# A change to a kernel

A Trainium2 kernel in raw Bass for eight cores. Each change is traced through the code before it is run; then its result is given, and at the end why.

## The inputs

From the reference program:

~~~python
kernel_name = 'mk_seq_postln_d1_jaxref_2048_fbcebd'
def setup_inputs(seed: int = 0):
    np.random.seed(seed)
    _w = jnp.asarray
    def _L0_attn_setup():
        import jax, jax.numpy as jnp
        import numpy as np
        D_MODEL = 2048
        N_HEADS = 16
        HEAD_DIM = D_MODEL // N_HEADS
        NEG_BIG = -1e+30
        key = jax.random.key(seed)
        ks = jax.random.split(key, 9)
        B, T = (2, 2048)
        s_in = 1.0 / np.sqrt(D_MODEL)
        s_hd = 1.0 / np.sqrt(D_MODEL)
        return {'q_input': jax.random.normal(ks[0], (B, T, D_MODEL), dtype=jnp.float32), 'Wq': jax.random.normal(ks[1], (D_MODEL, D_MODEL), dtype=jnp.float32) * s_in, 'bq': jnp.zeros((D_MODEL,), dtype=jnp.float32), 'Wk': jax.random.normal(ks[2], (HEAD_DIM, D_MODEL), dtype=jnp.float32) * s_in, 'bk': jnp.zeros((HEAD_DIM,), dtype=jnp.float32), 'Wv': jax.random.normal(ks[3], (HEAD_DIM, D_MODEL), dtype=jnp.float32) * s_in, 'bv': jnp.zeros((HEAD_DIM,), dtype=jnp.float32), 'Wo': jax.random.normal(ks[4], (D_MODEL, D_MODEL), dtype=jnp.float32) * s_hd, 'bo': jnp.zeros((D_MODEL,), dtype=jnp.float32)}
    _L0_attn_in = _L0_attn_setup()
    def _L0_ffn_setup():
        import jax, jax.numpy as jnp
        import numpy as np
        B, S, D, H = (4, 2048, 2048, 8192)
        def fwht(x):
            orig_shape = x.shape
            n = orig_shape[-1]
            x = x.reshape(-1, n)
            h = 1
            while h < n:
                xb = x.reshape(-1, n // (2 * h), 2, h)
                a = xb[:, :, 0, :]
                b = xb[:, :, 1, :]
                x = jnp.stack([a + b, a - b], axis=2).reshape(-1, n)
                h *= 2
            scale = jnp.asarray(1.0 / np.sqrt(n), dtype=x.dtype)
            return (x * scale).reshape(orig_shape)
        key = jax.random.key(seed)
        kx, k1, k2, k3 = jax.random.split(key, 4)
        x = jax.random.normal(kx, (B, S, D), dtype=jnp.float32)
        W1 = jax.random.normal(k1, (H, D), dtype=jnp.float32) * (1.0 / np.sqrt(D))
        W2 = jax.random.normal(k2, (D, H), dtype=jnp.float32) * (1.0 / np.sqrt(H))
        W3 = jax.random.normal(k3, (H, D), dtype=jnp.float32) * (1.0 / np.sqrt(D))
        return {'x': x, 'W1': W1, 'W2': W2, 'W3': W3}
    _L0_ffn_in = _L0_ffn_setup()
    _d = {
        "L0_attn_q_input": _L0_attn_in["q_input"],
        "L0_attn_Wq": _L0_attn_in["Wq"],
        "L0_attn_bq": _L0_attn_in["bq"],
        "L0_attn_Wk": _L0_attn_in["Wk"],
        "L0_attn_bk": _L0_attn_in["bk"],
        "L0_attn_Wv": _L0_attn_in["Wv"],
        "L0_attn_bv": _L0_attn_in["bv"],
        "L0_attn_Wo": _L0_attn_in["Wo"],
        "L0_attn_bo": _L0_attn_in["bo"],
        "L0_ffn_W1": _L0_ffn_in["W1"],
        "L0_ffn_W2": _L0_ffn_in["W2"],
        "L0_ffn_W3": _L0_ffn_in["W3"],
    }
    _x0 = _d["L0_attn_q_input"]
    _d["L0_attn_q_input"] = jax.random.normal(jax.random.fold_in(jax.random.key(seed), 1), (2, 4096, 2048), dtype=_x0.dtype)
    del _x0
    return _d
~~~

## The kernel

This version passes the check below. Parts that the changes do not touch are left out, as marked.

~~~python
import contextlib
import numpy as np
import ml_dtypes
import concourse.bass as bass
import concourse.mybir as mybir
from concourse.bass_utils import run_bass_kernel_spmd
F32 = mybir.dt.float32
BF16 = mybir.dt.bfloat16
U8 = mybir.dt.uint8
AF = mybir.ActivationFunctionType
AX = mybir.AxisListType
B, T, D, HN, HD, HF = 2, 4096, 2048, 16, 128, 8192
DC = D // 128
J = 8
NG = 4
SC = float(1.0 / np.sqrt(128.0))
FW = float(1.0 / np.sqrt(8192.0))
NEG = -1.0e30
EPS_LN = 1.0e-5
def build_program():
    nc = bass.Bass("TRN2", target_bir_lowering=False)
    XBT = nc.dram_tensor("XBT", [D, T], BF16, kind="ExternalInput")
    XTOWN = nc.dram_tensor("XTOWN", [128, DC * 1024], BF16, kind="ExternalInput")
    XOWN = nc.dram_tensor("XOWN", [1024, D], F32, kind="ExternalInput")
    WQS = nc.dram_tensor("WQS", [4, 128, 16 * 512], BF16, kind="ExternalInput")
    WKS = nc.dram_tensor("WKS", [128, DC * 128], BF16, kind="ExternalInput")
    WVS = nc.dram_tensor("WVS", [128, DC * 128], BF16, kind="ExternalInput")
    WOS = nc.dram_tensor("WOS", [4, 128, 16 * 512], BF16, kind="ExternalInput")
    W1S = nc.dram_tensor("W1S", [64, 128, DC * 128], BF16, kind="ExternalInput")
    W3S = nc.dram_tensor("W3S", [64, 128, DC * 128], BF16, kind="ExternalInput")
    W2T = nc.dram_tensor("W2T", [HF, D], BF16, kind="ExternalInput")
    BQC = nc.dram_tensor("BQC", [128, 16], F32, kind="ExternalInput")
    BKC = nc.dram_tensor("BKC", [128, 1], F32, kind="ExternalInput")
    BVC = nc.dram_tensor("BVC", [128, 1], F32, kind="ExternalInput")
    BOR = nc.dram_tensor("BOR", [1, D], F32, kind="ExternalInput")
    CONSTI = nc.dram_tensor("CONSTI", [128, 448], BF16, kind="ExternalInput")
    MASKI = nc.dram_tensor("MASKI", [128, 2048], F32, kind="ExternalInput")
    EPSI = nc.dram_tensor("EPSI", [128, 2], F32, kind="ExternalInput")
    OUT = nc.dram_tensor("OUT", [J, 128, D], F32, kind="ExternalOutput")
    W2P = nc.dram_tensor("W2P", [2, 64, 128, 1024], BF16)
    X1S = nc.dram_tensor("X1S", [J, 128, D], F32)
    stack = contextlib.ExitStack()
    with stack:
        ent = stack.enter_context
        def sem(name):
            return ent(nc.semaphore(name))
        GA = ent(nc.sbuf_tensor("GA", [128, 196608], U8))
        CB = ent(nc.sbuf_tensor("CB", [128, 448], BF16))
        BQ = ent(nc.sbuf_tensor("BQ", [128, 16], F32))
        BK = ent(nc.sbuf_tensor("BK", [128, 1], F32))
        BV = ent(nc.sbuf_tensor("BV", [128, 1], F32))
        BO2 = ent(nc.sbuf_tensor("BO2", [1, 2 * D], BF16))
        RR = ent(nc.sbuf_tensor("RR", [1, 1024], F32))
        RB2 = ent(nc.sbuf_tensor("RB2", [1, 1024], BF16))
        LNS = ent(nc.sbuf_tensor("LNS", [128, 64], F32))
        EPSB = ent(nc.sbuf_tensor("EPSB", [128, 2], F32))
        pb = [ent(nc.psum_tensor("pb%d" % i, [128, 512], F32)) for i in range(8)]
        dCB = sem("dCB")
        dMask = sem("dMask")
        dBQ = sem("dBQ")
        dEPS = sem("dEPS")
# ... lines 62 to 71 left out
        dP0in = [sem("dP0in%d" % i) for i in range(2)]
        dP0out = [sem("dP0out%d" % i) for i in range(2)]
        dWO = [sem("dWO%d" % i) for i in range(2)]
        dSpill = [sem("dSpill%d" % i) for i in range(2)]
        dW1 = [sem("dW1%d" % i) for i in range(2)]
        dW3 = [sem("dW3%d" % i) for i in range(2)]
        dW2 = [sem("dW2%d" % i) for i in range(4)]
        dX1 = [sem("dX1%d" % i) for i in range(2)]
        dOUT = [sem("dOUT%d" % i) for i in range(2)]
        tK = sem("tK")
        tV = sem("tV")
        tVT = sem("tVT")
        tP0 = sem("tP0")
        tQ = sem("tQ")
        tQK = sem("tQK")
        tRS = sem("tRS")
        tRB = sem("tRB")
        tO = sem("tO")
        tXT = sem("tXT")
        tG = sem("tG")
        tL = sem("tL")
        tH = sem("tH")
        tDtau = sem("tDtau")
        tDend = sem("tDend")
        vBOd = sem("vBOd")
        vBOc = sem("vBOc")
        vP0 = sem("vP0")
        vMask = sem("vMask")
        vPair = sem("vPair")
# ... lines 101 to 105 left out
        vAggr = sem("vAggr")
        vMR = sem("vMR")
        vNB = sem("vNB")
        vXC = sem("vXC")
        vHM = sem("vHM")
        vD = sem("vD")
        sK = sem("sK")
        sV = sem("sV")
        sVT = sem("sVT")
        sP0 = sem("sP0")
        sQ = sem("sQ")
        sE = sem("sE")
        sLn = sem("sLn")
        sRs = sem("sRs")
        sNM = sem("sNM")
        sXC = sem("sXC")
        sXT = sem("sXT")
        sSil = sem("sSil")
        sHid = sem("sHid")
        block = ent(nc.Block())
        GB = GA.bitcast(BF16)
        GF = GA.bitcast(F32)
        def vb(off, n):
            return GB[:, off // 2: off // 2 + n]
        def vf(off, n):
            return GF[:, off // 4: off // 4 + n]
        O_R = 0
        O_XTB = 0
        O_WQ = 0
        O_HID = 0
        O_KT = 65536
        O_VP = 73728
        O_MASK = 81920
        O_PB = 90112
        O_RECB = 98304
        O_VT = 102400
        O_P0 = 104448
        O_S1 = 104448
        O_KSQ = 120832
        O_B = 131072
        O_C = 163840
        R = vf(O_R, J * D)
# ... lines 148 to 153 left out
        qT = vb(O_B, DC * 1024)
        woB = [vb(O_B + i * 16384, 8192) for i in range(2)]
        x1T = vb(O_B, DC * 1024)
        S1g = vf(O_B, 4 * D)
        xTown = vb(O_C, DC * 1024)
        attnT = vb(O_C, DC * 1024)
        hid = vb(O_HID, 64 * 1024)
        S1 = [vf(O_S1 + i * 8192, 2048) for i in range(2)]
        p0_wi = [vb(O_P0 + k * 4096, 2048) for k in range(2)]
        p0_st = [vb(O_P0 + 8192 + k * 4096, 2048) for k in range(2)]
        wkB = vb(O_B, 2048)
        wvB = vb(O_B + 4096, 2048)
        xtb = [vb(O_XTB + i * 16384, 8192) for i in range(2)]
        wqb = [vb(O_WQ + i * 16384, 8192) for i in range(2)]
        x1tm = [vb(O_KSQ + i * 4096, 2048) for i in range(2)]
        w1b = [vb(O_C + i * 4096, 2048) for i in range(2)]
        w3b = [vb(O_C + 8192 + i * 4096, 2048) for i in range(2)]
        silu = [vf(O_C + 16384 + i * 4096, 1024) for i in range(2)]
        hbuf = [vb(O_C + 24576 + i * 2048, 1024) for i in range(2)]
        NW2 = 4
        w2pb = [vb(O_C + i * 2048, 1024) for i in range(NW2)]
        x1rl = [vf(O_C + 8192 + i * 4096, 1024) for i in range(2)]
        outst = [vf(O_C + 16384 + i * 8192, 2048) for i in range(2)]
        IDN = CB[:, 0:128]
        H128 = CB[:, 128:256]
        H64 = CB[0:64, 256:320]
        H64B = CB[64:128, 256:320]
        ONEC = CB[:, 320:321]
        ONER = CB[0:1, 320:448]
        NU = J * NG
        NP0 = 64
        P0U = 16
        def n_exp(k, g):
            return NG * 4 * (k * (k + 1) // 2) + g * 4 * (k + 1)
        N_EXP = n_exp(J, 0)
        E_SW = n_exp(P0U // NG, P0U % NG)
        def score_bank(n):
            return (0, 1)[n % 2] if n < E_SW else (0, 1, 6, 7)[(n - E_SW) % 4]
        def tensor(e):
            def mm(out, lhsT, rhs, start, stop, tp=None):
                if tp is None:
                    return e.matmul(out, lhsT, rhs, start=start, stop=stop,
                                    skip_group_check=True)
                return e.matmul(out, lhsT, rhs, start=start, stop=stop,
                                skip_group_check=True, tile_position=tp)
            def p0_step(j):
                if j >= NP0:
                    return
                wi = p0_wi[j % 2]
                e.wait_ge(dP0in[j % 2], 32 * (j // 2 + 1))
                for q4 in range(4):
                    ps = pb[6 + q4 % 2]
                    if q4 < 2:
                        if j > 0:
                            e.wait_ge(vP0 if j % 2 == 0 else sP0, 4 * ((j - 1) // 2) + q4 + 3)
                    else:
                        e.wait_ge(sP0 if j % 2 == 0 else vP0, 4 * (j // 2) + q4 - 1)
                    mm(ps[0:64, :], H64, wi[0:64, q4 * 512:q4 * 512 + 512], True, True, tp=(0, 0))
                    mm(ps[64:128, :], H64B, wi[64:128, q4 * 512:q4 * 512 + 512], True, True,
                       tp=(64, 64)).then_inc(tP0, 1)
# ... lines 214 to 265 left out
            pair = 0
            def rb(u):
                e.wait_ge(vRS, 4 * u + 2)
                if u > 0:
                    e.wait_ge(vRec, u)
                mm(pb[5][:], ONER, RB2[0:1, 0:512], True, False)
                e.wait_ge(vRS, 4 * u + 4)
                mm(pb[5][:], ONER, RB2[0:1, 512:1024], False, True).then_inc(tRB, 1)
            for k in range(J):
                for g in range(NG):
                    u = k * NG + g
                    ntile = 4 * (k + 1)
                    n0 = n_exp(k, g)
                    def av(it):
                        nn = n0 + it
                        if it == 0 and u >= 2:
# ... lines 282 to 318 left out
            for oc in range(4):
                sl = oc % 2
                e.wait_ge(dWO[sl], 16 * (oc // 2 + 1))
                for k in range(J):
# ... lines 323 to 326 left out
                    elif oc > 0:
                        e.wait_ge(vO, (oc - 1) * J + (k + 6 if k < 2 else k) + 1)
                    for h in range(HN):
                        mm(po[:], attnT[:, h * 1024 + k * 128:h * 1024 + k * 128 + 128],
                           woB[sl][:, h * 512:h * 512 + 512], h == 0, False)
                    mm(po[:], ONER, BO2[0:1, oc * 512:oc * 512 + 512], False, False)
                    mm(po[:], ONER, BO2[0:1, 2048 + oc * 512:2048 + oc * 512 + 512],
                       False, True).then_inc(tO, 1)
            for k in range(J):
                for c4 in range(4):
# ... lines 337 to 350 left out
                    m.then_inc(tXT, 1)
            def h128(tau):
                sl = tau % 2
                for th in range(2):
                    e.wait_ge(vHM, 2 * tau + th + 1)
                    mm(pb[4 * sl + th][:], H128, hbuf[sl][:, th * 512:th * 512 + 512],
                       True, True).then_inc(tH, 1)
            e.wait_ge(sXT, 4 * J)
            for tau in range(64):
# ... lines 360 to 362 left out
                for c in range(DC):
                    for th in range(2):
                        if c == 0 and tau >= 2:
                            e.wait_ge(sHid, 2 * (tau - 2) + th + 1)
                        m = mm(pb[base + th][:], w1b[sl][:, c * 128:c * 128 + 128],
                               x1T[:, c * 1024 + th * 512:c * 1024 + th * 512 + 512],
                               c == 0, c == DC - 1)
                        if c == DC - 1:
                            m.then_inc(tG, 1)
                e.wait_ge(dW3[sl], 16 * (tau // 2 + 1))
                for c in range(DC):
                    for th in range(2):
                        if c == 0 and tau >= 2:
                            e.wait_ge(vHM, 2 * (tau - 2) + th + 1)
                        m = mm(pb[base + 2 + th][:], w3b[sl][:, c * 128:c * 128 + 128],
                               x1T[:, c * 1024 + th * 512:c * 1024 + th * 512 + 512],
                               c == 0, c == DC - 1)
                        if c == DC - 1:
                            m.then_inc(tL, 1)
                if tau > 0:
                    h128(tau - 1)
            h128(63)
            e.wait_ge(sHid, 128)
            for tg in range(2):
                for dh in range(2):
                    ps_ = 2 * tg + dh
                    for tau in range(64):
                        t = ps_ * 64 + tau
                        e.wait_ge(dW2[t % NW2], 16 * (t // NW2 + 1))
                        for tt in range(4):
                            k = tg * 4 + tt
                            for th in range(2):
                                if tau == 0 and ps_ > 0:
                                    e.wait_ge(vD, 8 * (ps_ - 1) + 2 * tt + th + 1)
                                m = mm(pb[tt * 2 + th][:],
                                       hid[:, tau * 1024 + k * 128:tau * 1024 + k * 128 + 128],
                                       w2pb[t % NW2][:, th * 512:th * 512 + 512],
                                       tau == 0, tau == 63)
                            if tau == 63:
                                m.then_inc(tDend, 1)
                            elif tt == 3:
                                m.then_inc(tDtau, 1)
        def vector(e):
            def p0_step(j):
                if j >= NP0 or j % 2 == 0:
                    return
                for q4 in range(4):
                    e.wait_ge(tP0, 4 * j + q4 + 1)
                    if q4 == 0 and j >= 2:
                        e.wait_ge(dP0out[1], 32 * (j // 2))
                    e.tensor_copy(p0_st[1][:, q4 * 512:q4 * 512 + 512],
                                  pb[6 + q4 % 2][:]).then_inc(vP0, 1)
            e.wait_ge(dBOh, 16)
            for cc in range(4):
                sl = slice(cc * 512, cc * 512 + 512)
                e.wait_ge(dBOr, 16 * (cc + 1))
                if cc > 0:
                    e.wait_ge(vBOc, cc)
                e.tensor_sub(RR[0:1, 512:1024], RR[0:1, 0:512], BO2[0:1, sl]).then_inc(vBOd, 1)
                e.wait_ge(vBOd, cc + 1)
                e.tensor_copy(BO2[0:1, 2048 + cc * 512:2048 + cc * 512 + 512],
                              RR[0:1, 512:1024]).then_inc(vBOc, 1)
# ... lines 425 to 428 left out
            attn4 = attnT.rearrange("p (h x) -> p h x", x=1024)
            def fin(u):
                k, g = u // NG, u % NG
                e.wait_ge(tRB, u + 1)
                if u >= 2:
                    e.wait_ge(vAT, u - 1)
                e.reciprocal(recB[u % 2], pb[5][:]).then_inc(vRec, 1)
                e.wait_ge(vRec, u + 1)
                if u == 0:
                    e.wait_ge(tQ, 16)
                e.tensor_mul(attn4[:, 4 * g:4 * g + 4, k * 128:k * 128 + 128],
                             pb[2 + g % 2][:], recB[u % 2]).then_inc(vAT, 1)
            e.wait_ge(dMask, 16)
            e.wait_ge(vBOc, 4)
            for k in range(J):
                for g in range(NG):
                    u = k * NG + g
                    ntile = 4 * (k + 1)
                    n0 = n_exp(k, g)
                    def pair_of(it):
                        p = (n0 + it) // 2
                        e.wait_ge(sE, n0 + it + 1)
                        if p >= 2:
                            e.wait_ge(tRS, p - 1)
                        e.tensor_add(pbuf[6 + p % 2], pbuf[(n0 + it - 1) % 6],
                                     pbuf[(n0 + it) % 6]).then_inc(vPair, 1)
# ... lines 455 to 481 left out
            for oc in range(4):
                for k in range(J):
                    e.wait_ge(tO, oc * J + k + 1)
                    e.tensor_add(R[:, k * 2048 + oc * 512:k * 2048 + oc * 512 + 512],
                                 pb[k % 6][:],
                                 R[:, k * 2048 + oc * 512:k * 2048 + oc * 512 + 512]).then_inc(vO, 1)
            def stats(x, i):
                st = LNS[:, (i % 2) * 32:(i % 2) * 32 + 32]
                for cc in range(4):
                    e.bn_stats(st[:, cc * 6:cc * 6 + 6],
                               x[:, cc * 512:cc * 512 + 512]).then_inc(vBN, 1)
                e.wait_ge(vBN, 4 * i + 4)
                e.bn_aggr(st[:, 24:26], st[:, 0:24]).then_inc(vAggr, 1)
                e.wait_ge(sRs, i + 1)
                e.tensor_mul(st[:, 28:29], st[:, 24:25], st[:, 27:28]).then_inc(vMR, 1)
                e.wait_ge(vMR, i + 1)
                e.tensor_scalar_mul(st[:, 29:30], st[:, 28:29], -1.0).then_inc(vNB, 1)
            for k in range(J):
                e.wait_ge(vO, 3 * J + k + 1)
                if k >= 2:
                    e.wait_ge(sNM, k - 1)
                stats(R[:, k * 2048:k * 2048 + 2048], k)
                e.wait_ge(sNM, k + 1)
                if k >= 2:
                    e.wait_ge(tXT, 4 * (k - 1))
                e.tensor_copy(x1tm[k % 2][:, 1024:2048], S1[k % 2][:, 1024:2048]).then_inc(vXC, 1)
            for tau in range(64):
                sl = tau % 2
                for th in range(2):
                    if th == 0 and tau >= 2:
                        e.wait_ge(tH, 2 * (tau - 1))
                    e.wait_ge(sSil, 2 * tau + th + 1)
                    e.wait_ge(tL, 2 * tau + th + 1)
                    e.tensor_mul(hbuf[sl][:, th * 512:th * 512 + 512],
                                 silu[sl][:, th * 512:th * 512 + 512],
                                 pb[4 * sl + 2 + th][:]).then_inc(vHM, 1)
            for tg in range(2):
                for dh in range(2):
                    ps_ = 2 * tg + dh
                    for tt in range(4):
                        if tg == 1 and dh == 0:
                            e.wait_ge(sNM, J + tt + 1)
                        e.wait_ge(tDend, 4 * ps_ + tt + 1)
                        e.wait_ge(dX1[dh], 16 * (4 * tg + tt + 1))
                        for th in range(2):
                            o = tt * 2048 + dh * 1024 + th * 512
                            e.tensor_add(S1g[:, o:o + 512], pb[tt * 2 + th][:],
                                         x1rl[dh][:, th * 512:th * 512 + 512]).then_inc(vD, 1)
                for tt in range(4):
                    i = J + 4 * tg + tt
                    e.wait_ge(vD, 8 * (2 * tg + 1) + 2 * tt + 2)
                    e.wait_ge(sNM, i - 1)
                    stats(S1g[:, tt * 2048:tt * 2048 + 2048], i)
        def scalar(e):
            def p0_step(j):
                if j >= NP0 or j % 2 == 1:
                    return
                for q4 in range(4):
                    e.wait_ge(tP0, 4 * j + q4 + 1)
                    if q4 == 0 and j >= 2:
                        e.wait_ge(dP0out[0], 32 * (j // 2))
                    e.copy(p0_st[0][:, q4 * 512:q4 * 512 + 512],
                           pb[6 + q4 % 2][:]).then_inc(sP0, 1)
# ... lines 545 to 547 left out
            for blk in range(8):
                sl = blk % 2
                e.wait_ge(tK, blk + 1)
                e.activation(kT[:, blk * 512:blk * 512 + 512], pb[sl][:], AF.Identity,
                             bias=BK[:]).then_inc(sK, 1)
                e.wait_ge(tV, blk + 1)
                if blk >= 2:
                    e.wait_ge(tVT, 4 * (blk - 1))
                e.activation(vTs[sl], pb[2 + sl][:], AF.Identity, bias=BV[:]).then_inc(sV, 1)
                for st in range(4):
                    sig = blk * 4 + st
                    e.wait_ge(tVT, sig + 1)
                    e.copy(vP[:, sig * 128:sig * 128 + 128],
                           pb[4 + st % 2][:, 0:128]).then_inc(sVT, 1)
                p0_step(j0)
                p0_step(j0 + 1)
                j0 += 2
            e.wait_ge(dBQ, 16)
            for h in range(HN):
                bset = 0 if h % 2 == 0 else 2
                e.wait_ge(tQ, h + 1)
                for th in range(2):
                    e.activation(qT[:, h * 1024 + th * 512:h * 1024 + th * 512 + 512],
                                 pb[bset + th][:], AF.Identity, bias=BQ[:, h:h + 1]).then_inc(sQ, 1)
                p0_step(j0)
                j0 += 1
            nmask = 0
            for k in range(J):
                for g in range(NG):
                    ntile = 4 * (k + 1)
                    n0 = n_exp(k, g)
                    for it in range(ntile):
# ... lines 580 to 587 left out
                        e.activation(pbuf[nn % 6], pb[score_bank(nn)][:], AF.Exp,
                                     scale=SC).then_inc(sE, 1)
                    p0_step(j0)
                    p0_step(j0 + 1)
                    j0 += 2
            def rstd(i):
                st = LNS[:, (i % 2) * 32:(i % 2) * 32 + 32]
                e.wait_ge(vAggr, i + 1)
                e.activation(st[:, 26:27], st[:, 25:26], AF.Ln, bias=EPSB[:, 1:2]).then_inc(sLn, 1)
                e.wait_ge(sLn, i + 1)
                e.activation(st[:, 27:28], st[:, 26:27], AF.Exp, scale=-0.5).then_inc(sRs, 1)
                e.wait_ge(sRs, i + 1)
                e.wait_ge(vNB, i + 1)
                return st
            e.wait_ge(dEPS, 16)
            e.wait_ge(tO, 4 * J)
            e.wait_ge(dP0out[0], 32 * 32)
            e.wait_ge(dP0out[1], 32 * 32)
            for k in range(J):
# ... lines 607 to 611 left out
                e.activation(S1[k % 2], R[:, k * 2048:k * 2048 + 2048], AF.Identity,
                             bias=st[:, 29:30], scale=st[:, 27:28]).then_inc(sNM, 1)
                e.wait_ge(sNM, k + 1)
                if k >= 2:
                    e.wait_ge(tXT, 4 * (k - 1))
                e.copy(x1tm[k % 2][:, 0:1024], S1[k % 2][:, 0:1024]).then_inc(sXC, 1)
                for c4 in range(4):
# ... lines 619 to 621 left out
                    e.copy(dst, pb[4 + c4 % 2][:].rearrange("p (c x) -> p c x", x=128)).then_inc(sXT, 1)
            def hid_out(tau):
                sl = tau % 2
                for th in range(2):
                    e.wait_ge(tH, 2 * tau + th + 1)
                    e.activation(hid[:, tau * 1024 + th * 512:tau * 1024 + th * 512 + 512],
                                 pb[4 * sl + th][:], AF.Identity, scale=FW).then_inc(sHid, 1)
            for i in range(2):
                e.wait_ge(dSpill[i], 64)
            for tau in range(64):
                sl = tau % 2
                for th in range(2):
                    if th == 0 and tau > 0:
                        hid_out(tau - 1)
                    e.wait_ge(tG, 2 * tau + th + 1)
                    if th == 0 and tau >= 2:
                        e.wait_ge(vHM, 2 * (tau - 1))
                    e.activation(silu[sl][:, th * 512:th * 512 + 512], pb[4 * sl + th][:],
                                 AF.Silu).then_inc(sSil, 1)
            hid_out(63)
            for tg in range(2):
                for tt in range(4):
                    i = J + 4 * tg + tt
                    m = 4 * tg + tt
                    st = rstd(i)
                    if m >= 2:
                        e.wait_ge(dOUT[m % 2], 16 * (m // 2))
                    e.activation(outst[m % 2], S1g[:, tt * 2048:tt * 2048 + 2048], AF.Identity,
                                 bias=st[:, 29:30], scale=st[:, 27:28]).then_inc(sNM, 1)
        def gpsimd(e):
            srcs = W2T.rearrange("(a i) d -> i a d", i=128)
            def p0_step(j):
                if j >= NP0:
                    return
                wi = p0_wi[j % 2]
                if j >= 2:
                    e.wait_ge(tP0, 4 * (j - 1))
                e.dma_start(wi[0:64, :], srcs[2 * j]).then_inc(dP0in[j % 2], 16)
                e.dma_start(wi[64:128, :], srcs[2 * j + 1]).then_inc(dP0in[j % 2], 16)
# ... lines 661 to 689 left out
            for oc in range(4):
                sl = oc % 2
                if oc >= 2:
                    e.wait_ge(tO, J * (oc - 1))
                e.dma_start(woB[sl], WOS[oc]).then_inc(dWO[sl], 16)
            e.wait_ge(tO, 4 * J)
            for tau in range(64):
                sl = tau % 2
                if tau >= 2:
                    e.wait_ge(tG, 2 * (tau - 1))
                e.dma_start(w1b[sl], W1S[tau]).then_inc(dW1[sl], 16)
                if tau >= 2:
                    e.wait_ge(tL, 2 * (tau - 1))
                e.dma_start(w3b[sl], W3S[tau]).then_inc(dW3[sl], 16)
            e.wait_ge(vHM, 128)
            e.wait_ge(tH, 128)
            for tg in range(2):
                for dh in range(2):
                    for tt in range(4):
                        k = tg * 4 + tt
                        if k >= 1:
                            if tt > 0:
                                e.wait_ge(vD, 8 * (2 * tg + dh) + 2 * tt)
                            else:
                                e.wait_ge(vD, 8 * (2 * (tg - 1) + dh) + 8)
                        e.dma_start(x1rl[dh], X1S[k][:, dh * 1024:dh * 1024 + 1024]).then_inc(dX1[dh], 16)
                for tt in range(4):
                    m = 4 * tg + tt
                    e.wait_ge(sNM, J + m + 1)
                    e.dma_start(OUT[m], outst[m % 2]).then_inc(dOUT[m % 2], 16)
            for i in range(2):
                e.wait_ge(dOUT[i], 64)
        def sync(e):
            dsts = W2P.rearrange("a t i d -> i t a d", i=128)
            def p0_step(j):
                if j >= NP0:
                    return
                stb = p0_st[j % 2]
                sA = stb[0:64, :].rearrange("p (a d) -> p a d", a=2)
                sB = stb[64:128, :].rearrange("p (a d) -> p a d", a=2)
                e.wait_ge(sP0 if j % 2 == 0 else vP0, 4 * (j // 2) + 4)
                e.dma_start(dsts[2 * j], sA).then_inc(dP0out[j % 2], 16)
                e.dma_start(dsts[2 * j + 1], sB).then_inc(dP0out[j % 2], 16)
            e.dma_start(CB[:], CONSTI[:]).then_inc(dCB, 16)
            e.dma_start(maskP, MASKI[:]).then_inc(dMask, 16)
            e.dma_start(BQ[:], BQC[:]).then_inc(dBQ, 16)
            e.dma_start(EPSB[:], EPSI[:]).then_inc(dEPS, 16)
            e.dma_start(BK[:], BKC[:]).then_inc(dBK, 16)
            e.dma_start(BV[:], BVC[:]).then_inc(dBV, 16)
            for cc in range(4):
                if cc > 0:
                    e.wait_ge(vBOd, cc)
                e.dma_start(RR[0:1, 0:512], BOR[0:1, cc * 512:cc * 512 + 512]).then_inc(dBOr, 16)
            for j in range(32):
                p0_step(j)
            e.wait_ge(tQ, 16)
            e.dma_start(R.rearrange("p (j d) -> p j d", j=J),
                        XOWN.rearrange("(j p) d -> p j d", p=128)).then_inc(dR, 16)
            for j in range(32, NP0):
                p0_step(j)
            for k in range(J):
                e.wait_ge(sNM, k + 1)
                e.dma_start(X1S[k], S1[k % 2]).then_inc(dSpill[k % 2], 16)
            for i in range(2):
                e.wait_ge(dP0out[i], 32 * 32)
            e.wait_ge(vHM, 128)
            e.wait_ge(tH, 128)
            for t in range(256):
                if t >= NW2:
                    ps_, tau = (t - NW2) // 64, (t - NW2) % 64
                    if tau == 63:
                        e.wait_ge(tDend, 4 * (ps_ + 1))
                    else:
                        e.wait_ge(tDtau, 63 * ps_ + tau + 1)
                dh, tau = (t // 64) % 2, t % 64
                e.dma_start(w2pb[t % NW2], W2P[dh, tau]).then_inc(dW2[t % NW2], 16)
            for i in range(2):
                e.wait_ge(dOUT[i], 64)
        block.tensor(tensor)
        block.vector(vector)
        block.scalar(scalar)
        block.gpsimd(gpsimd)
        block.sync(sync)
    return nc
def _host_inputs(inputs):
    f32 = np.float32
# ... lines 776 to 787 left out
    C = np.ascontiguousarray
    bfc = ml_dtypes.bfloat16
    WQS = C(Wq.reshape(4, 512, 16, 128).transpose(0, 3, 2, 1)).reshape(4, 128, 16 * 512).astype(bfc)
    WOS = C(Wo.reshape(4, 512, 16, 128).transpose(0, 3, 2, 1)).reshape(4, 128, 16 * 512).astype(bfc)
    WKS = C(Wk.reshape(128, 16, 128).transpose(2, 1, 0)).reshape(128, 16 * 128).astype(bfc)
    WVS = C(Wv.reshape(128, 16, 128).transpose(2, 1, 0)).reshape(128, 16 * 128).astype(bfc)
# ... lines 794 to 801 left out
    CONST = np.zeros((128, 448), dtype=bf)
    CONST[:, 0:128] = np.eye(128, dtype=bf)
    def hadamard(n):
        M = np.array([[1.0]], dtype=np.float32)
        while M.shape[0] < n:
            M = np.block([[M, M], [M, -M]])
        return M
# ... lines 809 to 816 left out
    for core in range(8):
# ... lines 818 to 825 left out
        for q in range(4):
            m = np.where(q * 128 + sp >= r * 128 + tp, NEG, 0.0).astype(f32)
            maskP[:, q * 512:(q + 1) * 512] = np.tile(m, (1, 4))
# ... lines 829 to 836 left out
    return in_maps
def kernel(**inputs):
    in_maps = _host_inputs(inputs)
    nc = build_program()
    res = run_bass_kernel_spmd(nc, in_maps, core_ids=list(range(8)))
    out = np.empty((B, T, D), dtype=np.float32)
    for core in range(8):
        b, r = core // 4, core % 4
        o = np.asarray(res.results[core]["OUT"])
        for j in range(J):
            t0 = (4 * j + r) * 128
            out[b, t0:t0 + 128, :] = o[j]
    return out
~~~

## The check

Each version is built for the chip and then run in the instruction-level simulator with its race detector on. The run must end, and the outputs must be finite and agree with the reference within bounds. A version can fail by a data race, a semaphore race, a deadlock, NaN or inf, wrong values, a read of memory that it has not written, or a refusal by the build. The simulator fills memory that was never written with NaN and refuses most reads of bytes that still belong to an earlier tile.

## Change 1, to the kernel above

~~~diff
--- before.py
+++ after.py
@@ -3,6 +3,7 @@
 import ml_dtypes
 import concourse.bass as bass
 import concourse.mybir as mybir
+from concourse.alu_op_type import AluOpType as ALU
 from concourse.bass_utils import run_bass_kernel_spmd
 F32 = mybir.dt.float32
 BF16 = mybir.dt.bfloat16
@@ -52,7 +53,7 @@
         BO2 = ent(nc.sbuf_tensor("BO2", [1, 2 * D], BF16))
         RR = ent(nc.sbuf_tensor("RR", [1, 1024], F32))
         RB2 = ent(nc.sbuf_tensor("RB2", [1, 1024], BF16))
-        LNS = ent(nc.sbuf_tensor("LNS", [128, 64], F32))
+        LNS = ent(nc.sbuf_tensor("LNS", [128, 192], F32))
         EPSB = ent(nc.sbuf_tensor("EPSB", [128, 2], F32))
         pb = [ent(nc.psum_tensor("pb%d" % i, [128, 512], F32)) for i in range(8)]
         dCB = sem("dCB")
@@ -75,9 +76,10 @@
         dSpill = [sem("dSpill%d" % i) for i in range(2)]
         dW1 = [sem("dW1%d" % i) for i in range(2)]
         dW3 = [sem("dW3%d" % i) for i in range(2)]
-        dW2 = [sem("dW2%d" % i) for i in range(4)]
-        dX1 = [sem("dX1%d" % i) for i in range(2)]
-        dOUT = [sem("dOUT%d" % i) for i in range(2)]
+        dW2 = [sem("dW2%d" % i) for i in range(16)]
+        dX1 = [sem("dX1%d" % i) for i in range(4)]
+        dOUT = [sem("dOUT%d" % i) for i in range(4)]
+        dOUTR = sem("dOUTR")
         tK = sem("tK")
         tV = sem("tV")
         tVT = sem("tVT")
@@ -91,7 +93,7 @@
         tG = sem("tG")
         tL = sem("tL")
         tH = sem("tH")
-        tDtau = sem("tDtau")
+        tW2 = sem("tW2")
         tDend = sem("tDend")
         vBOd = sem("vBOd")
         vBOc = sem("vBOc")
@@ -109,6 +111,10 @@
         vXC = sem("vXC")
         vHM = sem("vHM")
         vD = sem("vD")
+        vBN2 = sem("vBN2")
+        vAggr2 = sem("vAggr2")
+        vNB2 = sem("vNB2")
+        vNM2 = sem("vNM2")
         sK = sem("sK")
         sV = sem("sV")
         sVT = sem("sVT")
@@ -122,6 +128,9 @@
         sXT = sem("sXT")
         sSil = sem("sSil")
         sHid = sem("sHid")
+        sLn2 = sem("sLn2")
+        sRs2 = sem("sRs2")
+        sNM2 = sem("sNM2")
         block = ent(nc.Block())
         GB = GA.bitcast(BF16)
         GF = GA.bitcast(F32)
@@ -170,10 +179,9 @@
         w3b = [vb(O_C + 8192 + i * 4096, 2048) for i in range(2)]
         silu = [vf(O_C + 16384 + i * 4096, 1024) for i in range(2)]
         hbuf = [vb(O_C + 24576 + i * 2048, 1024) for i in range(2)]
-        NW2 = 4
-        w2pb = [vb(O_C + i * 2048, 1024) for i in range(NW2)]
-        x1rl = [vf(O_C + 8192 + i * 4096, 1024) for i in range(2)]
-        outst = [vf(O_C + 16384 + i * 8192, 2048) for i in range(2)]
+        NW2 = 16
+        w2pb = [vb(O_C + 2048 * i, 1024)
+                for i in (14, 15, 0, 1, 4, 5, 2, 3, 6, 7, 8, 9, 10, 11, 12, 13)]
         IDN = CB[:, 0:128]
         H128 = CB[:, 128:256]
         H64 = CB[0:64, 256:320]
@@ -189,6 +197,8 @@
         E_SW = n_exp(P0U // NG, P0U % NG)
         def score_bank(n):
             return (0, 1)[n % 2] if n < E_SW else (0, 1, 6, 7)[(n - E_SW) % 4]
+        def ends(ps_):
+            return 8 if ps_ == 3 else 4
         def tensor(e):
             def mm(out, lhsT, rhs, start, stop, tp=None):
                 if tp is None:
@@ -369,6 +379,8 @@
                                c == 0, c == DC - 1)
                         if c == DC - 1:
                             m.then_inc(tG, 1)
+                if tau > 0:
+                    h128(tau - 1)
                 e.wait_ge(dW3[sl], 16 * (tau // 2 + 1))
                 for c in range(DC):
                     for th in range(2):
@@ -379,29 +391,38 @@
                                c == 0, c == DC - 1)
                         if c == DC - 1:
                             m.then_inc(tL, 1)
-                if tau > 0:
-                    h128(tau - 1)
-            h128(63)
-            e.wait_ge(sHid, 128)
-            for tg in range(2):
-                for dh in range(2):
-                    ps_ = 2 * tg + dh
-                    for tau in range(64):
-                        t = ps_ * 64 + tau
-                        e.wait_ge(dW2[t % NW2], 16 * (t // NW2 + 1))
-                        for tt in range(4):
-                            k = tg * 4 + tt
-                            for th in range(2):
-                                if tau == 0 and ps_ > 0:
-                                    e.wait_ge(vD, 8 * (ps_ - 1) + 2 * tt + th + 1)
-                                m = mm(pb[tt * 2 + th][:],
-                                       hid[:, tau * 1024 + k * 128:tau * 1024 + k * 128 + 128],
-                                       w2pb[t % NW2][:, th * 512:th * 512 + 512],
-                                       tau == 0, tau == 63)
-                            if tau == 63:
-                                m.then_inc(tDend, 1)
-                            elif tt == 3:
-                                m.then_inc(tDtau, 1)
+            def down(ps_, tau, tt, last):
+                tg, dh = ps_ // 2, ps_ % 2
+                t = ps_ * 64 + tau
+                k = tg * 4 + tt
+                e.wait_ge(dW2[t % NW2], 16 * (t // NW2 + 1))
+                for th in range(2):
+                    if tau == 0 and ps_ > 0:
+                        e.wait_ge(vD, 8 * (ps_ - 1) + 2 * tt + th + 1)
+                    m = mm(pb[tt * 2 + th][:],
+                           hid[:, tau * 1024 + k * 128:tau * 1024 + k * 128 + 128],
+                           w2pb[t % NW2][:, th * 512:th * 512 + 512],
+                           tau == 0, tau == 63)
+                if last:
+                    m.then_inc(tW2, 1)
+                elif tau == 63:
+                    m.then_inc(tDend, 1)
+            e.wait_ge(sHid, 126)
+            e.wait_ge(vHM, 126)
+            for ps_ in range(4):
+                for tt in (0, 1, 3, 2) if ps_ == 0 else (0, 1, 2, 3):
+                    if ps_ == 0 and tt == 3:
+                        h128(63)
+                    if ps_ == 0 and tt == 2:
+                        e.wait_ge(sHid, 128)
+                    for tau in range(4):
+                        down(ps_, tau, tt, tt == (2 if ps_ == 0 else 3))
+                for tau in range(4, 64 - ends(ps_)):
+                    for tt in range(4):
+                        down(ps_, tau, tt, tt == 3)
+                for tt in range(4):
+                    for tau in range(64 - ends(ps_), 64):
+                        down(ps_, tau, tt, tt == 3)
         def vector(e):
             def p0_step(j):
                 if j >= NP0 or j % 2 == 0:
@@ -515,23 +536,53 @@
                     e.tensor_mul(hbuf[sl][:, th * 512:th * 512 + 512],
                                  silu[sl][:, th * 512:th * 512 + 512],
                                  pb[4 * sl + 2 + th][:]).then_inc(vHM, 1)
-            for tg in range(2):
-                for dh in range(2):
-                    ps_ = 2 * tg + dh
+            def row_stats(tt):
+                return LNS[:, 64 + tt * 32:64 + tt * 32 + 32]
+            def residual(ps_, tt):
+                tg, dh = ps_ // 2, ps_ % 2
+                if tt < 3:
+                    e.wait_ge(tDend, 3 * ps_ + tt + 1)
+                else:
+                    e.wait_ge(tW2, 64 * (ps_ + 1))
+                e.wait_ge(dX1[tt], 16 * (tg + 1))
+                for th in range(2):
+                    o = tt * 2048 + dh * 1024 + th * 512
+                    e.tensor_add(S1g[:, o:o + 512], pb[tt * 2 + th][:],
+                                 S1g[:, o:o + 512]).then_inc(vD, 1)
+            def half_stats(ps_, tt):
+                dh = ps_ % 2
+                if ps_ == 2:
+                    e.wait_ge(sRs2, tt + 1)
+                for th in range(2):
+                    cc = 2 * dh + th
+                    o = tt * 2048 + cc * 512
+                    e.wait_ge(vD, 8 * ps_ + 2 * tt + th + 1)
+                    e.bn_stats(row_stats(tt)[:, cc * 6:cc * 6 + 6], S1g[:, o:o + 512]).then_inc(vBN2, 1)
+            def normalise(tg, tt):
+                i = 4 * tg + tt
+                st = row_stats(tt)
+                x = S1g[:, tt * 2048 + 1024:tt * 2048 + 2048]
+                e.wait_ge(vBN2, 16 * tg + 8 + 2 * tt + 2)
+                e.bn_aggr(st[:, 24:26], st[:, 0:24]).then_inc(vAggr2, 1)
+                e.wait_ge(sRs2, i + 1)
+                e.wait_ge(vAggr2, i + 1)
+                e.tensor_scalar(st[:, 28:29], st[:, 24:25], st[:, 27:28], -1.0,
+                                op0=ALU.mult, op1=ALU.mult).then_inc(vNB2, 1)
+                e.tensor_scalar(x, x, st[:, 24:25], st[:, 27:28],
+                                op0=ALU.subtract, op1=ALU.mult).then_inc(vNM2, 1)
+            for ps_ in range(4):
+                if ps_ < 3:
                     for tt in range(4):
-                        if tg == 1 and dh == 0:
-                            e.wait_ge(sNM, J + tt + 1)
-                        e.wait_ge(tDend, 4 * ps_ + tt + 1)
-                        e.wait_ge(dX1[dh], 16 * (4 * tg + tt + 1))
-                        for th in range(2):
-                            o = tt * 2048 + dh * 1024 + th * 512
-                            e.tensor_add(S1g[:, o:o + 512], pb[tt * 2 + th][:],
-                                         x1rl[dh][:, th * 512:th * 512 + 512]).then_inc(vD, 1)
-                for tt in range(4):
-                    i = J + 4 * tg + tt
-                    e.wait_ge(vD, 8 * (2 * tg + 1) + 2 * tt + 2)
-                    e.wait_ge(sNM, i - 1)
-                    stats(S1g[:, tt * 2048:tt * 2048 + 2048], i)
+                        residual(ps_, tt)
+                    for tt in range(4):
+                        half_stats(ps_, tt)
+                        if ps_ == 1:
+                            normalise(0, tt)
+                else:
+                    for tt in range(4):
+                        residual(ps_, tt)
+                        half_stats(ps_, tt)
+                        normalise(1, tt)
         def scalar(e):
             def p0_step(j):
                 if j >= NP0 or j % 2 == 1:
@@ -631,23 +682,26 @@
             for tau in range(64):
                 sl = tau % 2
                 for th in range(2):
-                    if th == 0 and tau > 0:
-                        hid_out(tau - 1)
                     e.wait_ge(tG, 2 * tau + th + 1)
                     if th == 0 and tau >= 2:
                         e.wait_ge(vHM, 2 * (tau - 1))
                     e.activation(silu[sl][:, th * 512:th * 512 + 512], pb[4 * sl + th][:],
                                  AF.Silu).then_inc(sSil, 1)
+                if tau > 0:
+                    hid_out(tau - 1)
             hid_out(63)
-            for tg in range(2):
-                for tt in range(4):
-                    i = J + 4 * tg + tt
-                    m = 4 * tg + tt
-                    st = rstd(i)
-                    if m >= 2:
-                        e.wait_ge(dOUT[m % 2], 16 * (m // 2))
-                    e.activation(outst[m % 2], S1g[:, tt * 2048:tt * 2048 + 2048], AF.Identity,
-                                 bias=st[:, 29:30], scale=st[:, 27:28]).then_inc(sNM, 1)
+            for i in range(J):
+                tt = i % 4
+                st = LNS[:, 64 + tt * 32:64 + tt * 32 + 32]
+                x = S1g[:, tt * 2048:tt * 2048 + 1024]
+                e.wait_ge(vAggr2, i + 1)
+                e.activation(st[:, 26:27], st[:, 25:26], AF.Ln, bias=EPSB[:, 1:2]).then_inc(sLn2, 1)
+                e.wait_ge(sLn2, i + 1)
+                e.activation(st[:, 27:28], st[:, 26:27], AF.Exp, scale=-0.5).then_inc(sRs2, 1)
+                e.wait_ge(sRs2, i + 1)
+                e.wait_ge(vNB2, i + 1)
+                e.activation(x, x, AF.Identity, bias=st[:, 28:29],
+                             scale=st[:, 27:28]).then_inc(sNM2, 1)
         def gpsimd(e):
             srcs = W2T.rearrange("(a i) d -> i a d", i=128)
             def p0_step(j):
@@ -701,24 +755,22 @@
                 if tau >= 2:
                     e.wait_ge(tL, 2 * (tau - 1))
                 e.dma_start(w3b[sl], W3S[tau]).then_inc(dW3[sl], 16)
-            e.wait_ge(vHM, 128)
-            e.wait_ge(tH, 128)
-            for tg in range(2):
-                for dh in range(2):
-                    for tt in range(4):
-                        k = tg * 4 + tt
-                        if k >= 1:
-                            if tt > 0:
-                                e.wait_ge(vD, 8 * (2 * tg + dh) + 2 * tt)
-                            else:
-                                e.wait_ge(vD, 8 * (2 * (tg - 1) + dh) + 8)
-                        e.dma_start(x1rl[dh], X1S[k][:, dh * 1024:dh * 1024 + 1024]).then_inc(dX1[dh], 16)
-                for tt in range(4):
-                    m = 4 * tg + tt
-                    e.wait_ge(sNM, J + m + 1)
-                    e.dma_start(OUT[m], outst[m % 2]).then_inc(dOUT[m % 2], 16)
-            for i in range(2):
-                e.wait_ge(dOUT[i], 64)
+            e.wait_ge(tL, 128)
+            for tt in range(4):
+                e.dma_start(S1g[:, tt * 2048:tt * 2048 + 2048], X1S[tt]).then_inc(dX1[tt], 16)
+            for tt in range(4):
+                e.wait_ge(sNM2, tt + 1)
+                e.wait_ge(vNM2, tt + 1)
+                e.dma_start(OUT[tt], S1g[:, tt * 2048:tt * 2048 + 2048]).then_inc(dOUT[tt], 16)
+            for tt in range(4):
+                e.wait_ge(dOUT[tt], 16)
+                e.dma_start(S1g[:, tt * 2048:tt * 2048 + 2048], X1S[4 + tt]).then_inc(dX1[tt], 16)
+            for tt in range(4):
+                e.wait_ge(sNM2, 4 + tt + 1)
+                e.dma_start(OUT[4 + tt][:, 0:1024],
+                            S1g[:, tt * 2048:tt * 2048 + 1024]).then_inc(dOUT[tt], 16)
+            for tt in range(4):
+                e.wait_ge(dOUT[tt], 32)
         def sync(e):
             dsts = W2P.rearrange("a t i d -> i t a d", i=128)
             def p0_step(j):
@@ -752,19 +804,29 @@
                 e.dma_start(X1S[k], S1[k % 2]).then_inc(dSpill[k % 2], 16)
             for i in range(2):
                 e.wait_ge(dP0out[i], 32 * 32)
-            e.wait_ge(vHM, 128)
-            e.wait_ge(tH, 128)
             for t in range(256):
+                if t == 0:
+                    e.wait_ge(tO, 4 * J)
+                if t == 2:
+                    e.wait_ge(tG, 126)
+                if t == 4:
+                    e.wait_ge(tL, 126)
+                if t == 6:
+                    e.wait_ge(tG, 128)
+                if t == 8:
+                    e.wait_ge(tL, 128)
+                if t == 10:
+                    e.wait_ge(vHM, 128)
+                if t == 14:
+                    e.wait_ge(tH, 128)
                 if t >= NW2:
-                    ps_, tau = (t - NW2) // 64, (t - NW2) % 64
-                    if tau == 63:
-                        e.wait_ge(tDend, 4 * (ps_ + 1))
-                    else:
-                        e.wait_ge(tDtau, 63 * ps_ + tau + 1)
-                dh, tau = (t // 64) % 2, t % 64
-                e.dma_start(w2pb[t % NW2], W2P[dh, tau]).then_inc(dW2[t % NW2], 16)
-            for i in range(2):
-                e.wait_ge(dOUT[i], 64)
+                    e.wait_ge(tW2, t - NW2 + 1)
+                e.dma_start(w2pb[t % NW2], W2P[(t // 64) % 2, t % 64]).then_inc(dW2[t % NW2], 16)
+            for tt in range(4):
+                e.wait_ge(vNM2, 4 + tt + 1)
+                e.dma_start(OUT[4 + tt][:, 1024:2048],
+                            S1g[:, tt * 2048 + 1024:tt * 2048 + 2048]).then_inc(dOUTR, 16)
+            e.wait_ge(dOUTR, 64)
         block.tensor(tensor)
         block.vector(vector)
         block.scalar(scalar)
~~~

### Trace

1. The diff in order.
 - Imports `AluOpType as ALU`. `LNS` grows from 64 to 192 fp32 columns.
 - Semaphores: `dW2` 4 to 16, `dX1` 2 to 4, `dOUT` 2 to 4. New `dOUTR`, `vBN2`, `vAggr2`, `vNB2`, `vNM2`, `sLn2`, `sRs2`, `sNM2`. `tDtau` becomes `tW2`.
 - `w2pb`: sixteen permuted 2048-byte slots over all of `O_C`. `x1rl` and `outst` go. `ends(ps_)` is added.
 - Tensor: `h128(tau-1)` moves before the up matmuls. The down projection has a per-tt head, a middle and a per-tt tail.
 - Vector: in-place residual in `S1g`, split statistics, half the normalisation.
 - Scalar: silu(tau) precedes `hid_out(tau-1)`. It normalises the low 1024 columns.
 - Gpsimd loads `S1g` from `X1S` and stores `OUT`. Sync stages the W2 loads and stores the last right halves.

2. Space. Per partition: 196608 + 896 + 64 + 4 + 4 + 8192 + 4096 + 2048 + 768 + 8 = 212688 bytes. The Trainium skill (SBUF) gives 224 KiB less 16 KiB, which is about 212,800. That leaves about 100 bytes. Rounding the four small tensors (BQ, BK, BV, EPSB) to 32 bytes gives 212768; rounding to 64 gives 212864. Only the first fits. A 128-byte rounding would give 213120 and not fit, so a small allocator risk remains. The highest new `LNS` index is 64 + 3*32 + 32 = 192, inside.

3. Does the swapped gate/up pipeline deadlock? At tau=2, gate waits `sHid` 1 and 2, from `hid_out(0)`. Scalar issues that after silu(1), which needs `tG` 3 and 4 (gate 1, earlier on PE). `hid_out(0)` needs `tH` 2, from h128(0) inside PE iteration 1 before up(1). h128(0) waits `vHM` 2, which needs `sSil` 2 and `tL` 2, both from iteration 0. At tau=63, h128(62) waits `vHM` 126, which needs `tL` 126 from iteration 62. Silu(63) waits `vHM` 124. The vector multiply for tau 63 waits `tH` 124. Each producer stands earlier on its own queue, so no cycle forms.

4. Banks in that pipeline. h128(tau-1) overwrites the gate banks of the other parity only after `vHM` of tau-1, which follows `sSil`, the silu read. Gate(tau+1) returns to those banks after `sHid` of tau-1. The up banks are guarded by `vHM` of tau-2. The left-out `base` line is unchanged, and `pb[4*sl+th]` in the readers agrees with it.

5. Do the W2 slots land on live bytes? Slots by t: 0→14, 1→15, 2→0, 3→1, 4→4, 5→5, 6→2, 7→3, 8→6, 9→7, 10→8, 11→9, 12→10, 13→11, 14→12, 15→13.
 - t=0,1: offsets 28672 to 32767, beyond `hbuf` (ends at 28672). Only `attnT`/`xTown` lay there; `tO` 32 ends the last `attnT` reads.
 - t=2,3: `w1b[0]`, last read by gate 62, `tG` 126.
 - t=4,5: `w3b[0]`, `tL` 126. t=6,7: `w1b[1]`, `tG` 128. t=8,9: `w3b[1]`, `tL` 128.
 - t=10 to 13: `silu[0]` and `silu[1]`, last read by vector, `vHM` 128.
 - t=14,15: `hbuf[0]` and `hbuf[1]`, `tH` 128.
 The permutation and thresholds match. `W2P` is complete by the kept `dP0out` waits.

6. The ps_=0 head on the banks. `sHid` 126 frees pb0,1 after hid_out(62); `vHM` 126 frees pb2,3. Order tt 0, 1, then h128(63), which waits `vHM` 127 and 128 and so also frees pb6,7 for tt=3. h128(63) writes pb4,5; tt=2 uses them only after `sHid` 128. The head reads `hid` for tau 0 to 3, long written. `hid` tau 63 is read after `sHid` 128.

7. `tW2` count. In the head, `last` is tt==2 for ps_=0 and tt==3 otherwise, always the final tt issued: 4 increments. Middle: 56 (48 for ps_=3). Tail at tt==3: 4 (8). Total 64 per pass, ascending in t. The matmul carrying `last` is th=1, and the Trainium skill (TensorE) says matmuls complete in program order, so the whole slot use is covered. Reload t=16 waits `tW2` 1; t=255 waits 240. The ps_=3 tail needs t=248 to 255 resident; tau up to 55 is released before it, so 16 slots suffice. For t=63 in pass 0, `tW2` 48 is reached in the middle. Each `dW2[i]` has one load in flight, since a reload follows the last use. No hang.

8. `tDend`: at tau 63, tt 0, 1, 2 only, three per pass, because tt=3 takes the `last` branch. `residual` waits 3*ps_+tt+1 (1 first, 8 at ps_=2 tt=1, 12 last), and tt=3 waits `tW2` 64, 128, 192, 256. The next pass writes pb[2tt+th] after `vD` 8*(ps_-1)+2tt+th+1, in the order of the residual increments. That closes PE against vector on PSUM.

9. Does the first `S1g` load overwrite `x1T`? Both are at `O_B`, 32768 bytes. Gpsimd waits `tL` 128, the last up matmul and, by PE order, every gate matmul. Is `X1S` written by then? Scalar waits both `dSpill` at 64 before silu(0), four spills of 16 each. `sSil` leads to `vHM`, which up(63) waited for, so `tL` 128 carries that order.

10. In-place reuse across token groups. `residual(0,tt)` and `residual(1,tt)` need `dX1[tt]` 16 and touch different column halves. `OUT[tt]` leaves after `sNM2` and `vNM2` tt+1. The reload waits `dOUT[tt]` 16, full completion. `residual(2,tt)` waits `dX1[tt]` 32. Could that wait trap the vector engine? `normalise(0,3)` was issued before it, and its `sRs2` 4 needs only `vAggr2` 4 and earlier scalar work, so the reload comes.

11. Statistics. `vBN2` totals 8 after ps_=0. `normalise(0,tt)` waits 8+2tt+2: 10, 12, 14, 16. For tg=1 it waits 26 to 32, matching 24 plus 2(tt+1). All four six-column groups are written before `bn_aggr` reads `st[:, 0:24]`. The Vector page warns that its DRAIN does not protect a same-engine read after write; here `vD`, `vBN2` and `vAggr2` waits stand before each dependent read, and column 27 is guarded by `sRs2`.

12. Are `st` columns 24 to 28 overwritten while read? `bn_aggr` for i=4+tt follows `dX1[tt]` 32, which follows gpsimd's waits on `sNM2` and `vNM2` tt+1. Those cover scalar's reads of 27, 28 and vector's reads of 24, 27. Scalar's new writes of 26, 27 wait `vAggr2` i+1, downstream of the same chain.

13. Arithmetic. Column 28 is mean*rstd*(-1), used as bias with scale rstd on columns 0:1024. Vector does (x-mean)*rstd on 1024:2048. Both are the same layer norm. Scalar touches its half after `vAggr2`, hence after all `vD` and `bn_stats`; vector's half is disjoint. Operands are fp32 SBUF with [128,1] pointer scalars, and an immediate beside a pointer is legal. Input and output coincide exactly, so the partial-overlap hazard of the two-port mode does not arise.

14. Output. Gpsimd stores the left half of `OUT[4+tt]` after `sNM2` 5 to 8; sync stores the right half after `vNM2` 5 to 8. `dOUT[tt]` 32 and `dOUTR` 64 are full totals. Sync reaches these after t=255, which does not depend on them. The removed `sNM` waits above 8 have no survivors. Lines left out of `scalar`, `vector` and `gpsimd` belong to earlier phases and are not judged.

15. Weighing. No fault was met. The riskiest new access is the `S1g` reload over rows still being stored, closed by `e.wait_ge(dOUT[tt], 16)`; next is the early W2 prefetch, closed by the staged waits of step 5. Residual doubts are the small margin and the builder's names for `tensor_scalar` arguments. The forecast is a pass.

Verdict before the run: it passes the check (chance of passing: 88 in 100).

### Result

The version passed the check. It also gave the right result on a Trainium2 chip.

## Why change 1 passed

A near version failed with a data race:

~~~text
RaceCondition: Single-core race (core 0)
WRITE(GA) without proper synchronization with prior op READ(GA) which is PE instruction #7678, but this WRITE is only synchronized with PE instructions through #7676. The current op is SDMA packets on HWDGE queue of SP (qSPDynamicHW) engines 0,1,2,3,4,5,6,7,8,9,10,11,12,13,14,15 (#151 on engine 0).
Prior Instruction I-10297 :  PE Matmult out=[dt.float32@pb5_set:[[512, 128], [1, 512]]] in=[dt.bfloat16@GA_set+66048:[[98304, 128], [1, 512]], dt.bfloat16@GA_set+83968:[[98304, 128], [1, 128]]] start_tensor_calc=True stop_tensor_calc=False tile_size=(128, 128) tile_position=(0, 0) 
[cut]
~~~

From that version to this one:

~~~diff
--- before.py
+++ after.py
@@ -80,4 +80,5 @@
         dX1 = [sem("dX1%d" % i) for i in range(4)]
         dOUT = [sem("dOUT%d" % i) for i in range(4)]
+        dOUTR = sem("dOUTR")
         tK = sem("tK")
         tV = sem("tV")
@@ -180,5 +181,6 @@
         hbuf = [vb(O_C + 24576 + i * 2048, 1024) for i in range(2)]
         NW2 = 16
-        w2pb = [vb(O_C + (i * 2048 + 28672) % 32768, 1024) for i in range(NW2)]
+        w2pb = [vb(O_C + 2048 * i, 1024)
+                for i in (14, 15, 0, 1, 4, 5, 2, 3, 6, 7, 8, 9, 10, 11, 12, 13)]
         IDN = CB[:, 0:128]
         H128 = CB[:, 128:256]
@@ -769,5 +771,5 @@
                             S1g[:, tt * 2048:tt * 2048 + 1024]).then_inc(dOUT[tt], 16)
             for tt in range(4):
-                e.wait_ge(dOUT[tt], 48)
+                e.wait_ge(dOUT[tt], 32)
         def sync(e):
             dsts = W2P.rearrange("a t i d -> i t a d", i=128)
@@ -824,7 +826,6 @@
                 e.wait_ge(vNM2, 4 + tt + 1)
                 e.dma_start(OUT[4 + tt][:, 1024:2048],
-                            S1g[:, tt * 2048 + 1024:tt * 2048 + 2048]).then_inc(dOUT[tt], 16)
-            for tt in range(4):
-                e.wait_ge(dOUT[tt], 48)
+                            S1g[:, tt * 2048 + 1024:tt * 2048 + 2048]).then_inc(dOUTR, 16)
+            e.wait_ge(dOUTR, 64)
         block.tensor(tensor)
         block.vector(vector)
~~~

The most fragile place is the W2 prefetch into `O_C` while the gate/up loop still reads its weights there. Sync releases t=4 and t=5 with `e.wait_ge(tL, 126)`, which covers the up matmuls only through tau 62. Gate 63, which PE issues next, still reads `w1b[1]`, at bytes 4096 to 8191 of `O_C`.

The passing order `(14, 15, 0, 1, 4, 5, 2, 3, ...)` puts t=4 and t=5 in slots 4 and 5, the dead `w3b[0]`. It holds slots 2 and 3 for t=6 and t=7, behind `e.wait_ge(tG, 128)`, the end of gate 63.

The near version used `(i * 2048 + 28672) % 32768`, which sends i=4 to byte 4096, the start of `w1b[1]`. The message's stationary read starts at bf16 element 83968. `O_C` is element 81920, so the read starts 4096 bytes in. Output `pb5` and moving element 66048 (`x1T`, c=0, th=1) fit gate 63's second matmul. The write was ordered only through #7676, likely the last matmul of up 62. The message names neither tau nor t, so the t=4 load is likely. The message gives the rule: a write needs an order after the earlier read.

The later slots pair with their last readers too: `w3b[1]` with `tL` 128, `silu` with `vHM` 128, `hbuf` with `tH` 128.

The trace in hindsight. The forecast was right. Step 5 decided it: it paired each slot with the tenant's last reader, including t=4,5 with `w3b[0]` and t=6,7 with `w1b[1]`, the pairing that the near version lacked. Step 7 is false at "56 (48 for ps_=3)". `range(4, 64 - ends(3))` is 4 to 55, which is 52 trips; 4 + 52 + 8 = 64, while 48 would give 60. Its total of 64 and its waits stand. The pass settles step 2's doubt about the small margin and step 15's about the `tensor_scalar` arguments.

To carry over. When prefetch slots are laid over buffers still in use, list for each slot the last reader of its old bytes and check that the wait before that slot's load covers that reader; a wait on the up matmuls of one tau does not cover the next tau's gate matmuls.
